# Double-buffering the gathered FFN slot rows: second `zs` buffer, split load semaphore, and re-placed loads and evacuations around rounds 0 and 1

A Trainium2 kernel in raw Bass, reviewed for correctness before it was run.

## The reference

~~~python
import numpy as np
import jax
import jax.numpy as jnp
def _softmax(x, axis=-1):
    return jax.nn.softmax(x, axis=axis)
def _gelu(x):
    return jax.nn.gelu(x, approximate=True)
def _silu(x):
    return jax.nn.silu(x)
def _sigmoid(x):
    return jax.nn.sigmoid(x)
def _layernorm(x, axis=-1, eps=1e-05):
    m = jnp.mean(x, axis=axis, keepdims=True)
    v = jnp.var(x, axis=axis, keepdims=True)
    return (x - m) / jnp.sqrt(v + eps)
def _scatter_add(tgt, idx, src, axis=0):
    return tgt.at[idx].add(src)
def _segment_sum(src, seg, n):
    return jax.ops.segment_sum(src, seg, n)
kernel_name = 'mk_audio_tower_d1_tok_audfeat512_r4_428c8b'
def setup_inputs(seed: int=0):
    np.random.seed(seed)
    _w = jnp.asarray
    def _rec_inputs():
        import jax
        import jax.numpy as jnp
        _rk = jax.random.key(seed)
        x = 7.22013e-05 + 1.00017 * jax.random.normal(jax.random.fold_in(_rk, 1), (16, 512, 128), jnp.float32)
        return x
    x = _rec_inputs()
    def _L0_tok_setup():
        import jax, jax.numpy as jnp
        import numpy as np
        PATCH_SIZES = [8, 16, 32]
        STRIDE_RATIO = 0.5
        CTX = 512
        NUM_FEATURES = 128
        D_MODEL = 128
        BATCH = 32
        def _n_patches(p):
            s = max(1, int(p * STRIDE_RATIO))
            return (CTX - p) // s + 1
        def _extract_patches(x, patch_size, stride):
            n = (x.shape[1] - patch_size) // stride + 1
            idx = jnp.arange(n)[:, None] * stride + jnp.arange(patch_size)[None, :]
            w = x[:, idx, :]
            return w.reshape(x.shape[0], n, patch_size * x.shape[2])
        def _forward(x, W0, b0, pos0, W1, b1, pos1, W2, b2, pos2, scale_emb):
            params = [(W0, b0, pos0), (W1, b1, pos1), (W2, b2, pos2)]
            outs = []
            for i, (p, (W, b, pos)) in enumerate(zip(PATCH_SIZES, params)):
                s = max(1, int(p * STRIDE_RATIO))
                pt = _extract_patches(x, p, s)
                y = jnp.einsum('bnk,dk->bnd', pt, W) + b
                n = pt.shape[1]
                y = y + pos[:, :n, :] + scale_emb[i]
                outs.append(y)
            return jnp.concatenate(outs, axis=1)
        key = jax.random.key(seed)
        ks = jax.random.split(key, 12)
        inp = {'x': jax.random.normal(ks[0], (BATCH, CTX, NUM_FEATURES), dtype=jnp.float32)}
        for i, p in enumerate(PATCH_SIZES):
            k_in = p * NUM_FEATURES
            n = _n_patches(p)
            inp[f'W{i}'] = jax.random.normal(ks[1 + 3 * i], (D_MODEL, k_in), dtype=jnp.float32) / np.sqrt(k_in)
            inp[f'b{i}'] = jax.random.normal(ks[2 + 3 * i], (D_MODEL,), dtype=jnp.float32) / np.sqrt(k_in)
            inp[f'pos{i}'] = 0.02 * jax.random.normal(ks[3 + 3 * i], (1, n, D_MODEL), dtype=jnp.float32)
        inp['scale_emb'] = jax.random.normal(ks[10], (len(PATCH_SIZES), D_MODEL), dtype=jnp.float32)
        return inp
    _L0_tok_all = _L0_tok_setup()
    _L0_tok_in = {k: v for k, v in _L0_tok_all.items() if k in ('W0', 'b0', 'pos0', 'W1', 'b1', 'pos1', 'W2', 'b2', 'pos2', 'scale_emb')}
    del _L0_tok_all
    def _L0_attn_setup():
        import jax, jax.numpy as jnp
        import numpy as np
        from math import sqrt
        key = jax.random.key(seed)
        k1, k2, k3, k4 = jax.random.split(key, 4)
        bs, N, D, H = (2, 1024, 128, 8)
        z = jax.random.normal(k1, (bs, N, D), dtype=jnp.float32)
        w_qkv = jax.random.normal(k2, (3 * D, D), dtype=jnp.float32) * (1.0 / sqrt(D))
        w_agg = jax.random.normal(k3, (D, D), dtype=jnp.float32) * (1.0 / sqrt(D))
        b_agg = jax.random.normal(k4, (D,), dtype=jnp.float32) * 0.01
        return {'z': z, 'w_qkv': w_qkv, 'w_agg': w_agg, 'b_agg': b_agg}
    _L0_attn_all = _L0_attn_setup()
    _L0_attn_in = {k: v for k, v in _L0_attn_all.items() if k in ('w_qkv', 'w_agg', 'b_agg')}
    del _L0_attn_all
    def _L0_ffn_setup():
        import jax, jax.numpy as jnp
        import numpy as np
        NUM_EXPERTS = 8
        TOP_K = 2
        key = jax.random.key(seed)
        k0, k1, k2, k3, k4 = jax.random.split(key, 5)
        sl, bs, hs, ffn = (512, 2, 128, 512)
        T = sl * bs
        x = jax.random.normal(k0, (sl, bs, hs), jnp.float32)
        expert_weights = jax.random.uniform(k1, (T, TOP_K), jnp.float32)
        expert_indices = jax.random.randint(k2, (T, TOP_K), 0, NUM_EXPERTS)
        w1 = jax.random.normal(k3, (NUM_EXPERTS, hs, ffn), jnp.float32) * hs ** (-0.5)
        w2 = jax.random.normal(k4, (NUM_EXPERTS, ffn, hs), jnp.float32) * ffn ** (-0.5)
        return dict(x=x, expert_weights=expert_weights, expert_indices=expert_indices, w1=w1, w2=w2)
    _L0_ffn_all = _L0_ffn_setup()
    _L0_ffn_in = {k: v for k, v in _L0_ffn_all.items() if k in ('expert_weights', 'expert_indices', 'w1', 'w2')}
    del _L0_ffn_all
    return {'x': x, 'L0_tok_W0': _L0_tok_in['W0'], 'L0_tok_b0': _L0_tok_in['b0'], 'L0_tok_pos0': _L0_tok_in['pos0'], 'L0_tok_W1': _L0_tok_in['W1'], 'L0_tok_b1': _L0_tok_in['b1'], 'L0_tok_pos1': _L0_tok_in['pos1'], 'L0_tok_W2': _L0_tok_in['W2'], 'L0_tok_b2': _L0_tok_in['b2'], 'L0_tok_pos2': _L0_tok_in['pos2'], 'L0_tok_scale_emb': _L0_tok_in['scale_emb'], 'L0_attn_w_qkv': _L0_attn_in['w_qkv'], 'L0_attn_w_agg': _L0_attn_in['w_agg'], 'L0_attn_b_agg': _L0_attn_in['b_agg'], 'L0_ffn_expert_weights': _L0_ffn_in['expert_weights'], 'L0_ffn_expert_indices': _L0_ffn_in['expert_indices'], 'L0_ffn_w1': _L0_ffn_in['w1'], 'L0_ffn_w2': _L0_ffn_in['w2']}
def reference(x, L0_tok_W0, L0_tok_b0, L0_tok_pos0, L0_tok_W1, L0_tok_b1, L0_tok_pos1, L0_tok_W2, L0_tok_b2, L0_tok_pos2, L0_tok_scale_emb, L0_attn_w_qkv, L0_attn_w_agg, L0_attn_b_agg, L0_ffn_expert_weights, L0_ffn_expert_indices, L0_ffn_w1, L0_ffn_w2):
    import jax
    import jax.numpy as jnp
    def _L0_tok_ref(x, W0, b0, pos0, W1, b1, pos1, W2, b2, pos2, scale_emb):
        import jax, jax.numpy as jnp
        import numpy as np
        PATCH_SIZES = [8, 16, 32]
        STRIDE_RATIO = 0.5
        CTX = 512
        NUM_FEATURES = 128
        D_MODEL = 128
        BATCH = 32
        def _n_patches(p):
            s = max(1, int(p * STRIDE_RATIO))
            return (CTX - p) // s + 1
        def _extract_patches(x, patch_size, stride):
            n = (x.shape[1] - patch_size) // stride + 1
            idx = jnp.arange(n)[:, None] * stride + jnp.arange(patch_size)[None, :]
            w = x[:, idx, :]
            return w.reshape(x.shape[0], n, patch_size * x.shape[2])
        def _forward(x, W0, b0, pos0, W1, b1, pos1, W2, b2, pos2, scale_emb):
            params = [(W0, b0, pos0), (W1, b1, pos1), (W2, b2, pos2)]
            outs = []
            for i, (p, (W, b, pos)) in enumerate(zip(PATCH_SIZES, params)):
                s = max(1, int(p * STRIDE_RATIO))
                pt = _extract_patches(x, p, s)
                y = jnp.einsum('bnk,dk->bnd', pt, W) + b
                n = pt.shape[1]
                y = y + pos[:, :n, :] + scale_emb[i]
                outs.append(y)
            return jnp.concatenate(outs, axis=1)
        return _forward(x, W0, b0, pos0, W1, b1, pos1, W2, b2, pos2, scale_emb)
    def _L0_attn_ref(z, w_qkv, w_agg, b_agg):
        import jax, jax.numpy as jnp
        import numpy as np
        from math import sqrt
        bs, N, D = z.shape
        H = 8
        Dh = D // H
        qkv = jnp.einsum('bnd,ed->bne', z, w_qkv).reshape(bs, N, 3, H, Dh)
        q, k, v = jnp.moveaxis(qkv, 2, 0)
        q = q.transpose(0, 2, 1, 3)
        k = k.transpose(0, 2, 1, 3)
        v = v.transpose(0, 2, 1, 3)
        scores = jnp.einsum('bhnd,bhmd->bhnm', q, k) / sqrt(Dh)
        attn = jax.nn.softmax(scores, axis=-1)
        sa = jnp.einsum('bhnm,bhmd->bhnd', attn, v)
        sa = sa.transpose(0, 2, 1, 3).reshape(bs, N, H * Dh)
        out = jnp.einsum('bnd,ed->bne', sa, w_agg) + b_agg
        return out
    def _L0_ffn_ref(x, expert_weights, expert_indices, w1, w2):
        import jax, jax.numpy as jnp
        import numpy as np
        NUM_EXPERTS = 8
        TOP_K = 2
        in_shape = x.shape
        hs = in_shape[-1]
        x_flat = x.reshape(-1, hs)
        T = x_flat.shape[0]
        flat_ids = expert_indices.reshape(-1)
        order = jnp.argsort(flat_ids)
        bin_ids = flat_ids[order]
        token_ids = order // TOP_K
        xg = x_flat[token_ids]
        y = jnp.zeros_like(xg)
        for e in range(NUM_EXPERTS):
            h = jax.nn.gelu(xg @ w1[e], approximate=False)
            y = jnp.where((bin_ids == e)[:, None], h @ w2[e], y)
        w = expert_weights.reshape(-1)[order][:, None]
        out = jnp.zeros((T, hs), x.dtype).at[token_ids].add(w * y)
        return out.reshape(in_shape)
    h = _L0_tok_ref(x, L0_tok_W0, L0_tok_b0, L0_tok_pos0, L0_tok_W1, L0_tok_b1, L0_tok_pos1, L0_tok_W2, L0_tok_b2, L0_tok_pos2, L0_tok_scale_emb)
    h = h + _L0_attn_ref(_layernorm(h, axis=-1), L0_attn_w_qkv, L0_attn_w_agg, L0_attn_b_agg)
    h = h + _L0_ffn_ref(_layernorm(h, axis=-1), L0_ffn_expert_weights, L0_ffn_expert_indices, L0_ffn_w1, L0_ffn_w2)
    return h
_drawn_inputs = setup_inputs
def setup_inputs(seed=0):
    import zlib
    import numpy as np
    out = dict(_drawn_inputs(seed))
    spreads = {}
    factors = {'L0_tok_b0': 3.687,
     'L0_tok_pos0': 6.07,
     'L0_tok_b1': 5.791,
     'L0_tok_pos1': 8.0,
     'L0_tok_b2': 8.0,
     'L0_tok_pos2': 8.0,
     'L0_attn_b_agg': 8.0}
    for name, (base, spread) in spreads.items():
        noise = np.random.default_rng([zlib.crc32(name.encode()), seed]).standard_normal(out[name].shape)
        drawn = base * np.exp(spread * noise) if base else spread * noise
        out[name] = jnp.asarray(drawn.astype(out[name].dtype))
    for name, factor in factors.items():
        out[name] = (out[name] * factor).astype(out[name].dtype)
    return out
~~~

## The kernel before

This version passed the check below.

Parts that the change does not touch are left out, as marked.

~~~python
from contextlib import ExitStack
import concourse.bass as bass
from concourse import mybir
F32 = mybir.dt.float32
F32R = mybir.dt.float32r
I32 = mybir.dt.int32
U32 = mybir.dt.uint32
ALU = mybir.AluOpType
ACT = mybir.ActivationFunctionType
AX_X = mybir.AxisListType.X
P = 128
BATCH, CTX = 16, 512
PATCHES = (8, 16, 32)
N_SCALE = tuple((CTX - p) // (p // 2) + 1 for p in PATCHES)
N_AT = (0, N_SCALE[0], N_SCALE[0] + N_SCALE[1])
N = sum(N_SCALE)
N0 = 104
N1 = N - N0
TILE_N = (N0, N1)
NE = N + 1
NB = -(-N // 32)
TAPS = sum(PATCHES)
TAP_AT = (0, PATCHES[0], PATCHES[0] + PATCHES[1])
GROUP = 8
GROUPS = BATCH // GROUP
HEADS, DH = 8, 16
HALF = HEADS // 2
EPS = 1e-5
PHASES = 4
T_FFN, TOP_K, EXPERTS, FFN = 1024, 2, 8, 512
FC = FFN // P
N_TILES = T_FFN * TOP_K // P + EXPERTS - 1
FFN_B = -(-T_FFN // N)
FJ = 2 * FFN_B
COLS = FJ * TOP_K
def ffn_rows(b, t):
    return max(0, min(TILE_N[t], T_FFN - N * b - N0 * t))
FFN_TILES = [(b, t) for b in range(FFN_B) for t in range(2) if ffn_rows(b, t)]
def table(b, t):
    return FFN_B * t + b
ROW = 132
ID, WEIGHT = P, P + 1
NO_TOKEN = 4096.0
E0 = 7
ROUND_TILES = (3, 3, 3, 3, 3, 3, 3, 2)
ROUNDS = len(ROUND_TILES)
ROUND = max(ROUND_TILES)
TILES_BEFORE = [sum(ROUND_TILES[:n]) for n in range(ROUNDS + 1)]
assert TILES_BEFORE[-1] == N_TILES
WT_PARTS = ((0, 2), (2, 4), (4, 6), (6, 8), (8, 16), (16, 24), (24, 32), (32, 40), (40, 48), (48, 56))
X_SUBS = (2, 2)
X_PARTS = (tuple((0, 0, ph, ph + 1) for ph in range(PHASES))
# ... lines 53 to 55 left out
UNITS = (unit(0, 0, 0, 4), unit(1, 0, 0, 4), unit(2, 0, 0, 8), unit(0, 0, 4, 4), unit(1, 0, 4, 4),
         unit(0, 1, 0, 4), unit(1, 1, 0, 8), unit(2, 1, 0, 8), unit(0, 1, 4, 4))
FIRST = 3
UNIT_AT = {0: 0, 1: 127, 2: 190}
PLAN = {-2: (0, 3, 11, 0, 0, 0), -1: (0, 4, 6, 0, 12, 12), 0: (16, 8, 0, 0, 7, 8), 1: (0, 5, 4, 0, 9, 6), 2: (0, 5, 5, 0, 9, 5),
        3: (0, 4, 5, 0, 16, 10), 4: (0, 8, 8, 0, 14, 6), 5: (0, 8, 8, 0, 12, 6), 6: (0, 5, 4, 0, 9, 6)}
PLACES = 6
MAX_ROW = (1, 3)
FIRST_ZEROS = 9
LAST_ZEROS = (3, 3)
FIRSTS = (0, 1, 2, 0)
SECOND = (1, 2, 0, 1)
C_IDENT, C_TRI, C_ONES, C_IOTA = 0, P, 2 * P, 3 * P
C_THR = C_IOTA + COLS * EXPERTS
C_LT = C_THR + P
C_TILE = C_LT + 64
C_IDS = C_TILE + N_TILES * EXPERTS
C_SEL = C_IDS + COLS
C_FREE = C_SEL + 2 * P
C_END = C_FREE + 1
# ... lines 76 to 86 left out
LEFT = [s for u in range(FIRST, len(UNITS)) for s in steps_of(u)]
# ... lines 88 to 99 left out
UNIT_ENDS = unit_ends()
# ... lines 101 to 110 left out
def build(nc, x0, x1, wt, pos, bias, wqkv, wagg, bagg, consts, ew, ei, w1, w2, z0, out):
    with ExitStack() as ctx:
        def sb(name, shape, dt=F32):
            return ctx.enter_context(nc.sbuf_tensor(name, shape, dt))
        def sem(name):
            return ctx.enter_context(nc.semaphore(name))
# ... lines 117 to 148 left out
        ew_sb = sb("ew_sb", [P, FJ, TOP_K])
        idx_u = sb("idx_u", [P, N_TILES], U32)
        ids_t = sb("ids_t", [P, FJ, TOP_K])
        same = sb("same", [P, FJ])
        same_id = sb("same_id", [P, FJ])
        same_w = sb("same_w", [P, FJ])
        ei_sb = sb("ei_sb", [P, FJ, TOP_K], I32)
        ei_f = sb("ei_f", [P, COLS])
        tiles_e = sb("tiles_e", [P, EXPERTS])
        lt_t = sb("lt_t", [P, EXPERTS, EXPERTS])
        base_e = sb("base_e", [P, EXPERTS])
        end_e = sb("end_e", [P, EXPERTS])
        base_s = sb("base_s", [P, EXPERTS])
        slot_f = sb("slot_f", [P, COLS])
        slot_u = sb("slot_u", [P, COLS], U32)
        te_f = sb("te_f", [P, N_TILES])
        te_i = sb("te_i", [P, N_TILES], I32)
        zero = sb("zero", [P, P])
        zs = sb("zs", [P, ROUND, ROW])
        slot_w = sb("slot_w", [P, N_TILES])
        stats2 = sb("stats2", [P, 2, 6])
        mv2 = sb("mv2", [P, 2, 2])
        var_eps2 = sb("var_eps2", [P, 2])
        rstd2 = sb("rstd2", [P, 2])
        z2 = sb("z2", [P, 2, 2, TOP_K, ROW])
        with nc.sbuf_tensor("counts", [P, 2, COLS, EXPERTS], F32) as counts, \
                nc.sbuf_tensor("onehot", [P, COLS, EXPERTS], F32) as onehot, \
                nc.sbuf_tensor("ahead0", [P, 16 + COLS, EXPERTS], F32) as ahead0, \
                nc.sbuf_tensor("ahead1", [P, 16 + COLS, EXPERTS], F32) as ahead1, \
                nc.sbuf_tensor("rank", [P, COLS, EXPERTS], F32) as rank, \
                nc.sbuf_tensor("cmp_t", [P, EXPERTS, 16], F32) as cmp_t, \
                nc.sbuf_tensor("te_t", [P, N_TILES, EXPERTS], F32) as te_t:
            pass
        ahead = (ahead0, ahead1)
        h1k = sb("h1k", [P, FFN_B, 2, P])
        h1 = sb("h1", [P, 2, 2, P])
        def x_shape(g):
            return [P, X_SUBS[g], PHASES, CTX // PHASES, GROUP // X_SUBS[g]]
        with nc.sbuf_tensor("x_raw0", x_shape(0), F32) as x_raw0, \
                nc.sbuf_tensor("x_hi0", x_shape(0), F32R) as x_hi0, \
                nc.sbuf_tensor("x_raw1", x_shape(1), F32) as x_raw1, \
                nc.sbuf_tensor("x_hi1", x_shape(1), F32R) as x_hi1, \
                nc.sbuf_tensor("w_raw", [P, TAPS, P], F32) as w_raw, \
                nc.sbuf_tensor("w_hi", [P, TAPS, P], F32R) as w_hi:
            pass
        with nc.sbuf_tensor("x_lo0", x_shape(0), F32R) as x_lo0, \
                nc.sbuf_tensor("x_gap0", x_shape(0), F32), \
                nc.sbuf_tensor("x_lo1", x_shape(1), F32R) as x_lo1, \
                nc.sbuf_tensor("x_gap1", x_shape(1), F32), \
                nc.sbuf_tensor("w_lo", [P, TAPS, P], F32R) as w_lo:
            pass
        x_raw, x_hi, x_lo = (x_raw0, x_raw1), (x_hi0, x_hi1), (x_lo0, x_lo1)
        w1_sb = sb("w1_sb", [P, EXPERTS, FFN])
        w2_sb = sb("w2_sb", [P, EXPERTS, FC, P])
        w1_now = sb("w1_now", [P, ROUND, FFN])
        w2_now = sb("w2_now", [P, ROUND, FC, P])
        hidT = sb("hidT", [P, ROUND, FC, P])
        zsT = sb("zsT", [P, ROUND, P])
        y_sb = sb("y_sb", [P, 2, ROUND, P])
        nmaxT = sb("nmaxT", [P, NE], F32R)
        sel_r = sb("sel_r", [P, 2, P], F32R)
        s_ps = ctx.enter_context(nc.psum_tensor("s_ps", [P, 4, 512], F32))
        m_ps = ctx.enter_context(nc.psum_tensor("m_ps", [P, 3, 512], F32))
        e_ps = ctx.enter_context(nc.psum_tensor("e_ps", [P, 512], F32))
        last_probs = w1_sb[:].rearrange("p e f -> p (e f)")[:, 0:2 * HALF * 2 * NE].rearrange(
            "p (b t u n) -> p b t u n", b=2, t=HALF, u=2)
        def q_hi(b):
            return pair_a[:, b % 2, :, 0]
        def k_a(b):
            return pair_a[:, b % 2, :, 1]
        def q_lo(b):
            return pair_b[:, b % 2, :, 1]
        def k_b(b):
            return pair_b[:, b % 2, :, 0]
        def qk_ps():
            return m_ps[:, 0, 0:2 * N].rearrange("p (w n) -> p w n", w=2)
        def agg_bank(b):
            return e_ps[:, 2 * P:4 * P] if b == BATCH - 2 else m_ps[:, 0, 2 * P:4 * P]
        def pair_of(banks):
            return m_ps[:, 1:3] if banks == 2 else s_ps[:, 2 * banks:2 * banks + 2]
        z_dram = nc.dram_tensor("z_slots", (N_TILES * P, ROW), F32, kind="Internal").ap()
        rows = out.rearrange("b n d -> (b n) d")
        ident = c_sb[:, C_IDENT:C_IDENT + P]
        consts_in, small_in = sem("consts_in"), sem("small_in")
        wqkv_in, agg_in = sem("wqkv_in"), sem("agg_in")
        idx_in, ew_in = sem("idx_in"), sem("ew_in")
        x_in = [sem(f"x_in{m}") for m in range(len(X_PARTS))]
        wt_in = [sem(f"wt_in{s}") for s in range(len(WT_PARTS))]
        w1_in, w2_in = sem("w1_in"), sem("w2_in")
        zero_set, z_cleared = sem("zero_set"), sem("z_cleared")
# ... lines 239 to 242 left out
        x_hi_ready, x_lo_ready = sem("x_hi_ready"), sem("x_lo_ready")
        tok_done, hT_ready = sem("tok_done"), sem("hT_ready")
        h_turned, h_ready = sem("h_turned"), sem("h_ready")
        stats_ready, mv_ready = sem("stats_ready"), sem("mv_ready")
        eps_added, rstd_ready, hb_ready = sem("eps_added"), sem("rstd_ready"), sem("hb_ready")
        z_ready, z_turned, zT_ready = sem("z_ready"), sem("z_turned"), sem("zT_ready")
        qk_done, v_done = sem("qk_done"), sem("v_done")
        qk_hi_ready, qk_lo_ready, v_ready = sem("qk_hi_ready"), sem("qk_lo_ready"), sem("v_ready")
        qk_placed = [sem(f"qk_placed{i}") for i in range(2)]
        units_set, max_in = sem("units_set"), sem("max_in")
        s1_done, max_ready = sem("s1_done"), sem("max_ready")
        max_half, max_placed, nmaxT_ready = sem("max_half"), sem("max_placed"), sem("nmaxT_ready")
        s2_done, probs_ready = sem("s2_done"), sem("probs_ready")
        pv_done, o_raw_ready, o_tok_ready = sem("pv_done"), sem("o_raw_ready"), sem("o_tok_ready")
        rden_ready, o_ready, oT_ready = sem("rden_ready"), sem("o_ready"), sem("oT_ready")
        agg_done, h1_ready = sem("agg_done"), sem("h1_ready")
        stored = [sem(f"stored{i}") for i in range(2)]
        route = sem("route")
        onehot_ready, counted, counts_ready, routed = (
            sem("onehot_ready"), sem("counted"), sem("counts_ready"), sem("routed"))
        stats2_ready, mv2_ready = sem("stats2_ready"), sem("mv2_ready")
        eps2_added, rstd2_ready, z2_ready = sem("eps2_added"), sem("rstd2_ready"), sem("z2_ready")
        z2_twice, idx_ready, slot_w_ready = sem("z2_twice"), sem("idx_ready"), sem("slot_w_ready")
        scattered = [sem(f"scattered{i}") for i in range(2)]
        zs_in, zs_turned, zsT_ready = sem("zs_in"), sem("zs_turned"), sem("zsT_ready")
        w1_ready, w2_ready, hid_done, hidT_ready = sem("w1_ready"), sem("w2_ready"), sem("hid_done"), sem("hidT_ready")
        y_done, y_ready = sem("y_done"), sem("y_ready")
        y_last = sem("y_last")
        y_out = [sem(f"y_out{i}") for i in range(2)]
        first_stored, pairs_ready = sem("first_stored"), sem("pairs_ready")
        block = ctx.enter_context(nc.Block())
        @block.sync
        def _(sp):
            def load_wt(n):
                lo, hi = WT_PARTS[n]
                sp.dma_start(w_raw[:, lo:hi], wt[:, lo:hi]).then_inc(wt_in[n], 16)
            def load_x(m):
                g, sub, p0, p1 = X_PARTS[m]
                sp.dma_start(x_raw[g][:, sub, p0:p1], x_of[g][:, sub, p0:p1]).then_inc(x_in[m], 16)
            for m in range(PHASES):
                load_x(m)
            load_wt(4)
            load_wt(5)
            load_x(4)
            load_x(5)
            for n in range(6, len(WT_PARTS)):
                load_wt(n)
            sp.dma_start(comb[:], pos).then_inc(small_in, 16)
            sp.dma_start(bias_sb[:], bias).then_inc(small_in, 16)
            sp.dma_start(ei_sb[:], ei).then_inc(idx_in, 16)
            sp.dma_start(c_sb[:], consts).then_inc(consts_in, 16)
            sp.dma_start(wqkv_sb[:].rearrange("p w n -> p (w n)"), wqkv.rearrange("p w n -> p (w n)")).then_inc(wqkv_in, 16)
            sp.dma_start(bagg_sb[:], bagg).then_inc(agg_in, 16)
# ... lines 296 to 302 left out
            def load_experts(lo, hi):
                sp.wait_ge(tok_done, units_for(GROUP - 1))
                sp.dma_start(w1_sb[:, lo:hi], w1[lo:hi].rearrange("e h f -> h e f")).then_inc(w1_in, 16)
                sp.dma_start(w2_sb[:, lo:hi], w2[lo:hi].rearrange("e (c p) d -> p e c d", p=P)).then_inc(w2_in, 16)
# ... lines 307 to 317 left out
                    place(b, pair_a, 0, u, slice(0, 2))
                sp.wait_ge(qk_lo_ready, b + 1)
                for u in range(2):
                    place(b, pair_a, 1, u, slice(0, 4, 3))
                if b:
                    for u in range(2):
                        place(b, pair_b, 0, u, slice(1, 3))
            def store_h1k(b):
                sp.wait_ge(h1_ready, b + 1)
                sp.dma_start(out[b][0:N0, :], h1k[0:N0, b, 0, :]).then_inc(first_stored, 16)
                sp.dma_start(out[b][N0:N, :], h1k[0:N1, b, 1, :]).then_inc(first_stored, 16)
            def store_h1(b):
                sp.wait_ge(h1_ready, b + 1)
                sp.dma_start(out[b][0:N0, :], h1[0:N0, b % 2, 0, :]).then_inc(stored[b % 2], 16)
                if b == BATCH - 1:
                    return
                sp.dma_start(out[b][N0:N, :], h1[0:N1, b % 2, 1, :]).then_inc(stored[b % 2], 16)
            def load_zs(n):
                if n:
                    sp.wait_ge(zs_turned, n)
                    sp.wait_ge(idx_ready, n)
                    sp.wait_ge(slot_w_ready, n)
                sp.dma_start(zs[:, 0:ROUND_TILES[n], :],
                             z_dram[TILES_BEFORE[n] * P:TILES_BEFORE[n + 1] * P, :].rearrange("(i p) d -> p i d", p=P)
                             ).then_inc(zs_in, 16)
            for c in range(-1, BATCH + 1):
                n = c - E0
                if n == 0:
                    load_zs(1)
                if c + 1 < BATCH:
                    place_qk(c + 1)
                if 1 <= c <= EXPERTS // 2:
                    load_experts(2 * c - 2, 2 * c)
                if n == -1:
                    for i in range(2):
                        sp.wait_ge(scattered[i], 16 * TOP_K * len([b for b, t in FFN_TILES if b % 2 == i]))
                    load_zs(0)
                if 0 <= n < ROUNDS - 2:
                    load_zs(n + 2)
                if 0 < c <= FFN_B:
                    store_h1k(c - 1)
                if FFN_B < c < BATCH - 1:
                    store_h1(c - 1)
                elif c == BATCH:
                    store_h1(c - 2)
                    store_h1(c - 1)
            for i in range(2):
                sp.wait_ge(y_out[i], 16 * sum(ROUND_TILES[i::2]))
                sp.wait_ge(stored[i], 32 * len([b for b in range(FFN_B, BATCH) if b % 2 == i]))
        @block.gpsimd
        def _(pool):
            g = nc.gpsimd
            g.memset(zero[:], 0.0).then_inc(zero_set, 1)
            g.memset(eps_t[:], EPS)
            g.memset(mhalf_t[:], -0.5)
            g.memset(qk[:, :, N:NE].bitcast(F32), 0.0)
# ... lines 374 to 399 left out
            def two_rows(b):
# ... lines 401 to 407 left out
                ids = ids_t[:].rearrange("p (t b) k -> p t b k", t=2)
                g.tensor_copy(z[:, :, :, ID], ids[:, :, b, :]).then_inc(z2_twice, 1)
                weights = ew_sb[:].rearrange("p (t b) k -> p t b k", t=2)
                g.tensor_copy(z[:, :, :, WEIGHT], weights[:, :, b, :]).then_inc(z2_twice, 1)
                pool.wait_ge(z2_twice, 3 * b + 3)
            def scatter(b, t, k):
                n, col = ffn_rows(b, t), table(b, t) * TOP_K + k
                g.indirect_dma_start(
                    z_dram, bass.IndirectOffsetOnAxis(ap=slot_u[0:n, col:col + 1], axis=0),
                    z2[0:n, b % 2, t, k, :], None).then_inc(scattered[b % 2], 16)
            def lo_x(m):
                g_, sub, p0, p1 = X_PARTS[m]
# ... lines 420 to 427 left out
            def scatter_y(n, i):
# ... lines 429 to 432 left out
                else:
                    pool.wait_ge(y_ready, TILES_BEFORE[n] + i + 1)
                if i == 0:
                    pool.wait_ge(idx_ready, n + 1)
                if i:
                    pool.wait_ge(y_out[n % 2], 16 * (sum(ROUND_TILES[n % 2:n:2]) + i))
                elif n:
                    pool.wait_ge(y_out[(n - 1) % 2], 16 * sum(ROUND_TILES[(n - 1) % 2:n:2]))
                else:
                    pool.wait_ge(first_stored, 32 * FFN_B)
                    pool.wait_ge(stored[FFN_B % 2], 32)
                at = TILES_BEFORE[n] + i
                g.indirect_dma_start(rows, bass.IndirectOffsetOnAxis(ap=idx_u[:, at:at + 1], axis=0),
                                     y_sb[:, n % 2, i, :], None, compute_op=ALU.add).then_inc(y_out[n % 2], 16)
            def fetch_w1(n, lo, hi):
                if not 0 <= n < ROUNDS:
                    return
                for i in range(lo, min(hi, ROUND_TILES[n])):
                    e = pool.value_load(te_i[0:1, TILES_BEFORE[n] + i:TILES_BEFORE[n] + i + 1],
                                        min_val=0, max_val=EXPERTS - 1)
                    if n:
                        pool.wait_ge(hid_done, TILES_BEFORE[n - 1] + i + 1)
                    g.tensor_copy(w1_now[:, i, :],
                                  w1_sb[:, bass.ds(e, 1), :].rearrange("p a f -> p (a f)")).then_inc(w1_ready, 1)
# ... lines 457 to 466 left out
            for c in range(-2, BATCH):
                n, b = c - E0, c - 2
                if n == 0:
                    pool.wait_ge(w1_in, 16 * EXPERTS // 2)
                    pool.wait_ge(tok_done, len(UNITS))
                    fetch_w1(0, 0, ROUND)
                paced = c < BATCH - 1
# ... lines 474 to 519 left out
        def _(act):
# ... lines 521 to 550 left out
            def half_nmaxT_copy(b):
                act.wait_ge(max_placed, b + 1)
                s.copy(nmaxT[0:64], e_ps[0:64, 0:NE]).then_inc(max_half, 1)
            def o_raw_copy(b):
                act.wait_ge(pv_done, b + 1)
# ... lines 556 to 559 left out
            def weigh_y(n):
# ... lines 561 to 563 left out
                if n >= 2:
                    act.wait_ge(y_out[n % 2], 16 * sum(ROUND_TILES[n % 2:n:2]))
                act.wait_ge(slot_w_ready, n + 1)
                for i in range(ROUND_TILES[n]):
                    at = TILES_BEFORE[n] + i
                    s.activation(y_sb[:, n % 2, i, :], e_ps[:, i * P:(i + 1) * P], ACT.Copy,
                                 scale=slot_w[:, at:at + 1]).then_inc(y_ready, 1)
            def last_y(i):
                n, at = ROUNDS - 1, TILES_BEFORE[ROUNDS - 1] + i
                act.wait_ge(y_done, ROUNDS)
                if i == 0:
                    act.wait_ge(y_out[n % 2], 16 * sum(ROUND_TILES[n % 2:n:2]))
                    act.wait_ge(slot_w_ready, n + 1)
                s.activation(y_sb[:, n % 2, i, :], e_ps[:, i * P:(i + 1) * P], ACT.Copy,
                             scale=slot_w[:, at:at + 1]).then_inc(y_last, 1)
            def last_exps(b):
                act.wait_ge(w1_ready, N_TILES)
# ... lines 581 to 587 left out
            def gelu(n, i):
                if not (0 <= n < ROUNDS and i < ROUND_TILES[n]):
                    return
                act.wait_ge(hid_done, TILES_BEFORE[n] + i + 1)
                s.activation(hidT[:, i].rearrange("p c s -> p (c s)"), e_ps[:] if i % 2 else m_ps[:, 1, :],
                             ACT.Gelu).then_inc(hidT_ready, 1)
            def first_zsT_copy():
                act.wait_ge(zs_turned, 1)
                m = ROUND_TILES[0]
                s.copy(zsT[:, 0:m, :].rearrange("p i s -> p (i s)"), e_ps[:, 0:m * P]).then_inc(zsT_ready, 1)
            def load_table(func):
                s.activation(warm[func][:], c_sb[:, C_ONES:C_ONES + 1], func)
# ... lines 600 to 678 left out
        def _(dve):
            v = nc.vector
            v.memset(m_ps[:], 0.0).then_inc(psum_set, 1)
            def hT_evac(u):
                scale, g, pieces = UNITS[u]
                bank = s_ps[:, u] if u <= FIRST else e_ps
                dve.wait_ge(tok_done, u + 1)
                at = 0
                for i, (first, n, b0, nb) in enumerate(pieces):
# ... lines 688 to 712 left out
            def prepare_consts():
                dve.wait_ge(consts_in, 16)
                v.tensor_copy(ident_r[:], ident).then_inc(consts_r, 1)
            def prepare_comb():
                dve.wait_ge(small_in, 32)
# ... lines 718 to 760 left out
            def route_slots():
# ... lines 762 to 769 left out
                v.tensor_copy(slot_u[:], slot_f[:])
                v.tensor_scalar(te_i[:], te_f[:], float(EXPERTS - 1), None, ALU.min).then_inc(routed, 1)
            def late_h_copy(b):
                dve.wait_ge(h_turned, b + 1)
# ... lines 774 to 824 left out
            def nmaxT_copy(b):
                dve.wait_ge(max_placed, b + 2)
                v.tensor_copy(nmaxT[64:P], e_ps[64:P, 0:NE]).then_inc(nmaxT_ready, 1)
            def turn(b):
                dve.wait_ge(o_raw_ready, b + 1)
# ... lines 830 to 879 left out
                    v.bn_stats(stats2[:, t, :], h1k[:, b, t, :]).then_inc(stats2_ready, 1)
                dve.wait_ge(stats2_ready, 2 * b + 2)
                for t in range(2):
                    v.bn_aggr(mv2[:, t, :], stats2[:, t, :]).then_inc(mv2_ready, 1)
            def ffn_z(b):
                dve.wait_ge(rstd2_ready, b + 1)
                if b >= 2:
                    dve.wait_ge(scattered[b % 2], 16 * TOP_K * 2 * (b // 2))
                for t in range(2):
                    v.tensor_scalar(z2[:, b % 2, t, 0, 0:P], h1k[:, b, t, :], mv2[:, t, 0:1], rstd2[:, t:t + 1],
                                    ALU.subtract, ALU.mult).then_inc(z2_ready, 1)
            def zsT_evac(n):
                if not 0 <= n < ROUNDS:
                    return
                m = ROUND_TILES[n]
                dve.wait_ge(zs_turned, n + 1)
                if n:
                    v.tensor_copy(zsT[:, 0:m, :].rearrange("p i s -> p (i s)"), e_ps[:, 0:m * P]).then_inc(zsT_ready, 1)
                v.tensor_copy(slot_w[:, TILES_BEFORE[n]:TILES_BEFORE[n + 1]], zs[:, 0:m, WEIGHT]).then_inc(slot_w_ready, 1)
                v.tensor_scalar(idx_u[:, TILES_BEFORE[n]:TILES_BEFORE[n + 1]], zs[:, 0:m, ID], c_sb[:, C_FREE:C_FREE + 1], None,
                                ALU.min).then_inc(idx_ready, 1)
            for m in range(PHASES):
                lo_x(m)
                lo_w(m)
            lo_w(4)
            lo_w(5)
            lo_x(4)
            lo_x(5)
            for n in range(6, len(WT_PARTS)):
                lo_w(n)
            prepare_comb()
            hT_evac(0)
            prepare_consts()
            set_units()
            route_onehot()
            hT_evac(1)
            route_ahead()
            route_tiles()
            hT_evac(2)
            for c in range(-2, BATCH + 1):
                n = c - E0
                if (c - 1, 1) in UNIT_ENDS:
                    hT_evac(UNIT_ENDS[(c - 1, 1)])
                if c == BATCH - 1:
                    last_maxima(c)
                elif 0 <= c < BATCH:
                    maxima(c, 0)
                if c == 0:
                    v_copy(0)
                if 0 <= c - 2 < FFN_B:
                    ffn_z(c - 2)
                if 0 < n < ROUNDS:
                    turn(c - 1)
                if 0 <= c < BATCH - 1:
                    maxima(c, 1)
                if n == 0:
                    zsT_evac(0)
                if c == BATCH:
                    last_norm(c - 1)
                    residual(c - 2)
                    last_residual(c - 1)
                    continue
                if c == BATCH - 1:
                    nmaxT_copy(c)
                elif c >= -1:
                    qk_low(c + 1)
                    if c >= 0:
                        take_max(c)
                if (c, 0) in UNIT_ENDS:
                    hT_evac(UNIT_ENDS[(c, 0)])
                if n >= 0:
                    zsT_evac(n + 1)
                if c - 1 >= 0 and not 0 < n < ROUNDS:
                    turn(c - 1)
                if c == BATCH - 1:
                    last_pads(c)
                if c - 1 >= 0:
                    norm(c - 1)
                if n >= 0 and c + 2 < BATCH:
                    late_h_copy(c + 2)
                if c + 2 < BATCH:
                    ln_stats(c + 2)
                if c == -2:
                    route_pairs()
                if c == 0:
                    route_slots()
                if c + 2 < BATCH and n <= 0:
                    ln_z(c + 2)
                if c == -2:
                    route_ends()
                if n == 2:
                    v.tensor_copy(sel_r[:].rearrange("p u n -> p (u n)"), c_sb[:, C_SEL:C_FREE]).then_inc(consts_r, 1)
                if 0 < c + 1 < BATCH:
                    v_copy(c + 1)
# ... lines 974 to 980 left out
        def _(pe):
            def tok(u, k, i, c):
                scale, g, pieces = UNITS[u]
                part = [n for n, (lo, hi) in enumerate(WT_PARTS) if lo == tap_at(scale, c)]
                if part and k == 0:
# ... lines 986 to 1007 left out
                if (u, k, i, c) == steps_of(u)[-1]:
                    mm.then_inc(tok_done, 1)
            def tok_waits(u, k, i, c):
                scale, g, pieces = UNITS[u]
# ... lines 1012 to 1032 left out
            def h_turn(b):
# ... lines 1034 to 1037 left out
                if 0 <= n < ROUNDS:
                    pe.wait_ge(hidT_ready, TILES_BEFORE[n] + (ROUND_TILES[n] - 1) // 2 * 2 + 1)
                h = hT[:, b // GROUP, b % GROUP]
                pe.transpose(m_ps[0:N0, 1, 0:P], h[:, 0:N0], ident)
                pe.transpose(m_ps[0:N1, 1, P:2 * P], h[:, N0:N], ident).then_inc(h_turned, 1)
            def z_turn(b):
                pe.wait_ge(z_ready, b * 2 + 2)
                pe.transpose(m_ps[:, 2, 0:N0], z_sb[0:N0, 0, :], ident[0:N0, 0:N0])
                pe.transpose(m_ps[:, 2, N0:N], z_sb[0:N1, 1, :], ident[0:N1, 0:N1]).then_inc(z_turned, 1)
            def project_qk(b):
                pe.wait_ge(zT_ready, b + 1)
# ... lines 1049 to 1052 left out
                for w in range(2):
                    mm = pe.matmul(m_ps[:, 0, w * N:(w + 1) * N], wqkv_sb[:, w, :], zT[:], start=True, stop=True)
                mm.then_inc(qk_done, 1)
            def project_v(b):
                pe.wait_ge(qk_lo_ready, b + 1)
# ... lines 1058 to 1067 left out
            def s1(b, blk):
# ... lines 1069 to 1076 left out
                for u in range(2):
                    four(s_ps, q_hi(b), k_a(b), blk, u, True, False)
                    mm = four(s_ps, q_lo(b), k_b(b), blk, u, False, True)
                mm.then_inc(s1_done, 1)
            def s1_pair(b, i):
                f, blk = divmod(i, 2)
# ... lines 1083 to 1093 left out
                for u in range(2):
                    four(dst, q_hi(b), k_a(b), blk, u, True, False, heads)
                    mm = four(dst, q_lo(b), k_b(b), blk, u, False, True, heads)
                mm.then_inc(s1_done, 1)
            def place_pair(b, f):
                pe.wait_ge(max_ready, 4 * b + 2 + 2 * f)
                if f == 0:
                    pe.wait_ge(y_last, ROUND_TILES[-1])
                for blk in range(2):
                    n = TILE_N[blk]
                    w = N0 if blk == 0 else NE - N0
                    mm = pe.matmul(e_ps[64 * f:64 * f + 64, N0 * blk:N0 * blk + w],
                                   nmax[0:n, blk, 2 * f:2 * f + 2].rearrange("p t r -> p (t r)").bitcast(F32),
                                   ident[0:n, 0:w], start=True, stop=True)
                mm.then_inc(max_placed, 1)
            def s2_pair_products(b, i):
                f, blk = divmod(i, 2)
# ... lines 1111 to 1118 left out
            def s2_pair_maxima(b, i):
# ... lines 1120 to 1126 left out
                for u in range(2):
                    for t in range(2):
                        rs = slice(32 * (2 * f + t), 32 * (2 * f + t) + 32)
                        mm = pe.matmul(dst[0:n, t, u * NE:(u + 1) * NE], sel_r[rs, u, 0:n], nmaxT[rs, :],
                                       start=False, stop=(u == 1))
                mm.then_inc(s2_done, 1)
            def place_max(b):
                pe.wait_ge(max_ready, b * 4 + 4)
                pe.wait_ge(zT_ready, b + 2)
                for blk in range(2):
                    n = TILE_N[blk]
                    w = N0 if blk == 0 else NE - N0
                    mm = pe.matmul(m_ps[:, 2, N0 * blk:N0 * blk + w], nmax[0:n, blk].rearrange("p t r -> p (t r)"),
                                   ident_r[0:n, 0:w], start=True, stop=True)
                mm.then_inc(max_placed, 1)
            def s2(b, blk):
                if blk == 0:
# ... lines 1144 to 1149 left out
                for u in range(2):
                    mm = four(s_ps, k_b(b), q_max, blk, u, False, u == 1)
                mm.then_inc(s2_done, 1)
            def pv(b, rs=range(2)):
                pe.wait_ge(probs_ready, b * 4 + 4)
# ... lines 1155 to 1157 left out
                for r in rs:
                    for blk in range(2):
                        n = TILE_N[blk]
                        for t in range(HALF):
                            mm = pe.matmul(m_ps[32 * t:32 * t + 32, 0, r * N:(r + 1) * N],
                                           v_aug[0:n, b % 2, blk, HALF * r + t, :],
                                           probs[0:n, blk, t, r, 0:N], start=(blk == 0), stop=(blk == 1))
                if rs[-1] == 1:
                    mm.then_inc(pv_done, 1)
            def last_pv(b, blk):
                pe.wait_ge(probs_ready, b * 4 + 3 + blk)
# ... lines 1169 to 1172 left out
                for r in range(2):
                    for t in range(HALF):
                        mm = pe.matmul(m_ps[32 * t:32 * t + 32, r, 0:N], v_aug[0:n, b % 2, blk, HALF * r + t, :],
                                       last_probs[0:n, blk, t, r, 0:N], start=(blk == 0), stop=(blk == 1))
                    if blk:
                        mm.then_inc(pv_done, 1)
            def aggregate(b):
                pe.wait_ge(oT_ready, b + 1)
                bank = agg_bank(b)
                if b + 1 < BATCH - 1:
                    pe.wait_ge(qk_lo_ready, b + 3)
                else:
                    pe.wait_ge(max_half, 1)
                    pe.wait_ge(nmaxT_ready, 1)
                pe.matmul(bank[0:N0, 0:P], o_T[:, 0:N0], wagg_sb[:], start=True, stop=True)
                pe.matmul(bank[0:N1, P:2 * P], o_T[:, N0:N], wagg_sb[:], start=True, stop=True).then_inc(agg_done, 1)
            def last_aggregate(b):
                pe.wait_ge(oT_ready, b + 1)
                pe.wait_ge(probs_ready, 4 * b + 4)
                pe.matmul(s_ps[0:N0, 0, 0:P], o_T[:, 0:N0], wagg_sb[:], start=True, stop=True).then_inc(agg_done, 1)
                pe.matmul(s_ps[0:N1, 1, 0:P], o_T[:, N0:N], wagg_sb[:], start=True, stop=True).then_inc(agg_done, 1)
            def zs_turn(n):
                if not 0 <= n < ROUNDS:
                    return
                pe.wait_ge(zs_in, 16 * (n + 1))
                if n:
                    pe.wait_ge(hidT_ready, TILES_BEFORE[n - 1] + 2)
                else:
                    pe.wait_ge(hT_ready, len(UNITS))
                    pe.wait_ge(w2_in, 16 * EXPERTS // 2)
                for i in range(ROUND_TILES[n]):
                    mm = pe.transpose(e_ps[:, i * P:(i + 1) * P], zs[:, i, 0:P], ident)
                mm.then_inc(zs_turned, 1)
            def hidden(n, i):
                if not (0 <= n < ROUNDS and i < ROUND_TILES[n]):
                    return
                pe.wait_ge(zsT_ready, n + 1)
                pe.wait_ge(w1_ready, TILES_BEFORE[n] + i + 1)
                if i == 0:
                    pe.wait_ge(h_ready, min(E0 + n + 2, BATCH))
                elif i == 1:
                    if n:
                        pe.wait_ge(y_ready, TILES_BEFORE[n])
                else:
                    pe.wait_ge(hidT_ready, TILES_BEFORE[n] + i - 1)
                for c in range(FC):
                    mm = pe.matmul((e_ps if i % 2 else m_ps[:, 1])[:, c * P:(c + 1) * P],
                                   w1_now[:, i, c * P:(c + 1) * P], zsT[:, i, :], start=True, stop=True)
                mm.then_inc(hid_done, 1)
            def down(n, lo, hi):
                if not 0 <= n < ROUNDS:
                    return
                for i in range(lo, min(hi, ROUND_TILES[n])):
                    pe.wait_ge(w2_ready, TILES_BEFORE[n] + i + 1)
                    if i == 0:
                        pe.wait_ge(hidT_ready, TILES_BEFORE[n + 1])
                        pe.wait_ge(zsT_ready, min(n + 2, ROUNDS))
                    for c in range(FC):
                        mm = pe.matmul(e_ps[:, i * P:(i + 1) * P], hidT[:, i, c, :],
                                       w2_now[:, i, c, :],
                                       start=(c == 0), stop=(c == FC - 1))
                    if i == ROUND_TILES[n] - 1:
                        mm.then_inc(y_done, 1)
            pe.wait_ge(zero_set, 1)
            for _ in range(FIRST_ZEROS):
                pe.matmul(e_ps[:, 0:P], zero[:], zero[:], start=True, stop=True)
            for u in range(FIRST):
                for s in steps_of(u):
# ... lines 1241 to 1330 left out
def constants(np):
# ... lines 1332 to 1335 left out
    c[:, C_IOTA:C_IOTA + COLS * EXPERTS] = np.tile(np.arange(EXPERTS), COLS)
    c[:, C_THR:C_THR + P] = np.tile(np.arange(16) * P, EXPERTS)
# ... lines 1338 to 1358 left out
def kernel(**inputs):
# ... lines 1360 to 1385 left out
    aps = [nc.dram_tensor(k, v.shape, mybir.dt.from_np(v.dtype), kind="ExternalInput").ap() for k, v in arrays.items()]
    out = nc.dram_tensor("out", (BATCH, N, P), F32, kind="ExternalOutput").ap()
# ... lines 1388 to 1391 left out
~~~

## The change

The change gives the FFN rounds two buffers for the rows read back from `z_slots`, so the load of round n+1 need not wait until round n has been transposed and its ids and weights copied out. The second buffer lies over memory that the tokenizer no longer needs, and its first load waits for the last tokenizer unit. Each buffer has its own load semaphore. Rounds 0 and 1 are now fetched together, round 1 one iteration earlier than before, and the vector engine copies out round 0's ids and weights after the `qk_low` and `take_max` work of the attention path.

~~~diff
--- before.py
+++ after.py
@@ -163,9 +163,9 @@
         slot_u = sb("slot_u", [P, COLS], U32)
         te_f = sb("te_f", [P, N_TILES])
         te_i = sb("te_i", [P, N_TILES], I32)
         zero = sb("zero", [P, P])
-        zs = sb("zs", [P, ROUND, ROW])
+        zs0 = sb("zs0", [P, ROUND, ROW])
         slot_w = sb("slot_w", [P, N_TILES])
         stats2 = sb("stats2", [P, 2, 6])
         mv2 = sb("mv2", [P, 2, 2])
         var_eps2 = sb("var_eps2", [P, 2])
@@ -204,8 +204,9 @@
         w2_now = sb("w2_now", [P, ROUND, FC, P])
         hidT = sb("hidT", [P, ROUND, FC, P])
         zsT = sb("zsT", [P, ROUND, P])
         y_sb = sb("y_sb", [P, 2, ROUND, P])
+        zs = (zs0, sb("zs1", [P, ROUND, ROW]))
         nmaxT = sb("nmaxT", [P, NE], F32R)
         sel_r = sb("sel_r", [P, 2, P], F32R)
         s_ps = ctx.enter_context(nc.psum_tensor("s_ps", [P, 4, 512], F32))
         m_ps = ctx.enter_context(nc.psum_tensor("m_ps", [P, 3, 512], F32))
@@ -263,9 +264,10 @@
         stats2_ready, mv2_ready = sem("stats2_ready"), sem("mv2_ready")
         eps2_added, rstd2_ready, z2_ready = sem("eps2_added"), sem("rstd2_ready"), sem("z2_ready")
         z2_twice, idx_ready, slot_w_ready = sem("z2_twice"), sem("idx_ready"), sem("slot_w_ready")
         scattered = [sem(f"scattered{i}") for i in range(2)]
-        zs_in, zs_turned, zsT_ready = sem("zs_in"), sem("zs_turned"), sem("zsT_ready")
+        zs_turned, zsT_ready = sem("zs_turned"), sem("zsT_ready")
+        zs_in = [sem(f"zs_in{i}") for i in range(2)]
         w1_ready, w2_ready, hid_done, hidT_ready = sem("w1_ready"), sem("w2_ready"), sem("hid_done"), sem("hidT_ready")
         y_done, y_ready = sem("y_done"), sem("y_ready")
         y_last = sem("y_last")
         y_out = [sem(f"y_out{i}") for i in range(2)]
@@ -332,27 +334,28 @@
                 if b == BATCH - 1:
                     return
                 sp.dma_start(out[b][N0:N, :], h1[0:N1, b % 2, 1, :]).then_inc(stored[b % 2], 16)
             def load_zs(n):
-                if n:
-                    sp.wait_ge(zs_turned, n)
-                    sp.wait_ge(idx_ready, n)
-                    sp.wait_ge(slot_w_ready, n)
-                sp.dma_start(zs[:, 0:ROUND_TILES[n], :],
+                if n == 1:
+                    sp.wait_ge(tok_done, len(UNITS))
+                elif n >= 2:
+                    sp.wait_ge(zs_turned, n - 1)
+                    sp.wait_ge(idx_ready, n - 1)
+                    sp.wait_ge(slot_w_ready, n - 1)
+                sp.dma_start(zs[n % 2][:, 0:ROUND_TILES[n], :],
                              z_dram[TILES_BEFORE[n] * P:TILES_BEFORE[n + 1] * P, :].rearrange("(i p) d -> p i d", p=P)
-                             ).then_inc(zs_in, 16)
+                             ).then_inc(zs_in[n % 2], 16)
             for c in range(-1, BATCH + 1):
                 n = c - E0
-                if n == 0:
-                    load_zs(1)
                 if c + 1 < BATCH:
                     place_qk(c + 1)
                 if 1 <= c <= EXPERTS // 2:
                     load_experts(2 * c - 2, 2 * c)
                 if n == -1:
                     for i in range(2):
                         sp.wait_ge(scattered[i], 16 * TOP_K * len([b for b, t in FFN_TILES if b % 2 == i]))
                     load_zs(0)
+                    load_zs(1)
                 if 0 <= n < ROUNDS - 2:
                     load_zs(n + 2)
                 if 0 < c <= FFN_B:
                     store_h1k(c - 1)
@@ -894,10 +897,10 @@
                 m = ROUND_TILES[n]
                 dve.wait_ge(zs_turned, n + 1)
                 if n:
                     v.tensor_copy(zsT[:, 0:m, :].rearrange("p i s -> p (i s)"), e_ps[:, 0:m * P]).then_inc(zsT_ready, 1)
-                v.tensor_copy(slot_w[:, TILES_BEFORE[n]:TILES_BEFORE[n + 1]], zs[:, 0:m, WEIGHT]).then_inc(slot_w_ready, 1)
-                v.tensor_scalar(idx_u[:, TILES_BEFORE[n]:TILES_BEFORE[n + 1]], zs[:, 0:m, ID], c_sb[:, C_FREE:C_FREE + 1], None,
+                v.tensor_copy(slot_w[:, TILES_BEFORE[n]:TILES_BEFORE[n + 1]], zs[n % 2][:, 0:m, WEIGHT]).then_inc(slot_w_ready, 1)
+                v.tensor_scalar(idx_u[:, TILES_BEFORE[n]:TILES_BEFORE[n + 1]], zs[n % 2][:, 0:m, ID], c_sb[:, C_FREE:C_FREE + 1], None,
                                 ALU.min).then_inc(idx_ready, 1)
             for m in range(PHASES):
                 lo_x(m)
                 lo_w(m)
@@ -931,10 +934,8 @@
                 if 0 < n < ROUNDS:
                     turn(c - 1)
                 if 0 <= c < BATCH - 1:
                     maxima(c, 1)
-                if n == 0:
-                    zsT_evac(0)
                 if c == BATCH:
                     last_norm(c - 1)
                     residual(c - 2)
                     last_residual(c - 1)
@@ -946,8 +947,10 @@
                     if c >= 0:
                         take_max(c)
                 if (c, 0) in UNIT_ENDS:
                     hT_evac(UNIT_ENDS[(c, 0)])
+                if n == 0:
+                    zsT_evac(0)
                 if n >= 0:
                     zsT_evac(n + 1)
                 if c - 1 >= 0 and not 0 < n < ROUNDS:
                     turn(c - 1)
@@ -1193,16 +1196,16 @@
                 pe.matmul(s_ps[0:N1, 1, 0:P], o_T[:, N0:N], wagg_sb[:], start=True, stop=True).then_inc(agg_done, 1)
             def zs_turn(n):
                 if not 0 <= n < ROUNDS:
                     return
-                pe.wait_ge(zs_in, 16 * (n + 1))
+                pe.wait_ge(zs_in[n % 2], 16 * (n // 2 + 1))
                 if n:
                     pe.wait_ge(hidT_ready, TILES_BEFORE[n - 1] + 2)
                 else:
                     pe.wait_ge(hT_ready, len(UNITS))
                     pe.wait_ge(w2_in, 16 * EXPERTS // 2)
                 for i in range(ROUND_TILES[n]):
-                    mm = pe.transpose(e_ps[:, i * P:(i + 1) * P], zs[:, i, 0:P], ident)
+                    mm = pe.transpose(e_ps[:, i * P:(i + 1) * P], zs[n % 2][:, i, 0:P], ident)
                 mm.then_inc(zs_turned, 1)
             def hidden(n, i):
                 if not (0 <= n < ROUNDS and i < ROUND_TILES[n]):
                     return
~~~

## The check

The check is the build for the chip, then a run in the instruction-level simulator with its race detector on. The run must end, and the outputs must be finite and agree with the reference within bounds. The ways it can end:

A. it passes
B. a data race: two accesses to the same memory (SBUF, PSUM or DRAM) that nothing orders, a PSUM bank conflict among them
C. a semaphore race: a wait that different increments can meet, or an increment or clear that is not ordered with a wait and can change what the wait sees
D. deadlock or hang: instructions wait on each other for ever, whether the build finds the cycle, the simulator stops, or the run times out
E. NaN or inf turns up in an output or on the way
F. wrong values: finite, but they differ from the reference by more than the check allows
G. a read of memory that was never written or still holds another tile's data, or an access out of bounds
H. the build refuses the kernel: no space, an operand or instruction that the hardware rules do not allow, or a check of the builder such as low-precision accumulation
I. the chip stops the program with an error

## The review, before the run

**Where `zs1` lies.** This is the riskiest point, because `zs1` is allocated after the `with ...: pass` blocks and so overlays tokenizer memory.
- From the common base, `x_raw0`, `x_hi0`, `x_raw1` and `x_hi1` take 16 KiB each, so `x_hi1` spans 48–64 KiB. `w_raw` starts at 64 KiB.
- The later tensors are `w1_sb` 16, `w2_sb` 16, `w1_now` 6, `w2_now` 6, `hidT` 6, `zsT` 1.5 and `y_sb` 3 KiB. `zs1` (3·132·4 = 1584 B) therefore occupies about 54.5–56.05 KiB, wholly inside `x_hi1`.
- `nmaxT` and `sel_r` slide up and end near 57.9 KiB, still inside `x_hi1`. They were there before, and are first written long after tokenizing. The peak of the overlay (120 KiB) does not grow.

**First write of `zs1`.** `load_zs(1)` waits `tok_done, len(UNITS)`, which is 9. `tok_done` rises once per unit on its last step, so 9 means every group-1 matmul reading `x_hi1` is done. The hi writers and the lo subtractions come before `tok_done` 9 through `x_hi_ready` and `x_lo_ready`. `zs0` keeps private memory, so `load_zs(0)` needs no such wait.

**Reuse of the buffers.** Round n overwrites what round n-2 used. PE reads are covered by `zs_turned, n - 1`, and the two DVE reads by `idx_ready, n - 1` and `slot_w_ready, n - 1`. Counts are one per round, so n-1 means rounds 0 to n-2 have finished. For n=2 the wait is for 1, which is round 0. Correct.

**Semaphore counts.** `zs_in[0]` takes rounds 0, 2, 4, 6 and `zs_in[1]` takes 1, 3, 5, 7. PE waits `16 * (n // 2 + 1)`: 16, 16, 32, 32, up to 64. Load n follows `zs_turned >= n-1`, which follows PE's wait on load n-2, so two loads never share a semaphore in flight. Rounds 0 and 1 do overlap, but on separate semaphores. All eight loads are issued: 0 and 1 at c=6, then `load_zs(n + 2)` for n=0..5.

**DRAM source.** Both early loads follow the SP waits on `scattered` (192 and 128), so every scatter into `z_dram` has landed.

**Orderings that used to come through `zs_in`.** Formerly `zs_turn(n)` knew that `zsT_evac(n-1)` had finished.
- The `e_ps` read in that evacuation is still covered, because `hidden(n-1, ·)` waits `zsT_ready, n`.
- The gelu read of `e_ps` is covered by `hidT_ready, TILES_BEFORE[n - 1] + 2`.
- The `weigh_y` read is covered by the `y_ready` wait in `hidden(n-1, 1)`.
- `zsT` is overwritten only after `zs_turned`, which PE raises after the earlier hidden matmuls.

**Deadlock on SP.** At c=6 SP now blocks for `tok_done` 9 before `store_h1(5)` and `place_qk(8)`. `PLAN` ends at c=6, and PE work there needs `place_qk(6)`, which SP issues first. `stored[1]` for batch 5 is needed only by later reuse of `h1`, by `scatter_y` and by SP's own wait at the end. No cycle found.

**Deadlock on DVE.** `zsT_evac(0)` moves behind `qk_low(8)` and `take_max(7)`. For round 0 it produces only `slot_w` and `idx_u`, since ACT makes `zsT` in `first_zsT_copy`. The consumers are `load_zs(2)`, `weigh_y(0)` and `scatter_y(0)`. `down(0)` already waits `zsT_ready` 2, from `zsT_evac(1)`, so `weigh_y(0)` was never earlier. SP at c=7 runs `place_qk(8)`, then `load_zs(2)`, which matches the DVE order.

**Indices and numerics.** PE and DVE both use `zs[n % 2]`. The last round loads two tiles and reads two. No arithmetic changes.

**Least trusted place.** The `tok_done` wait on SP at c=6, since parts of the PE schedule are not shown. An unshown use of the old `zs` or scalar `zs_in` would stop the build, but none is visible.

Chances: A 0.88, B 0.04, C 0.01, D 0.03, E 0.005, F 0.01, G 0.005, H 0.015, I 0.005.

Forecast: A

## The result

The version passed the check. It also gave the right result on a Trainium2 chip.

## An earlier try

An earlier version of this change failed with a semaphore race:

~~~text
SemaphoreRace: PE (I-4119) waits for semaphore $191 zs_in >= 16, which can be met by SP (I-176) (incremented it to 16) and also by SP (I-178) (incremented it to 32): on hardware the wait may pass after either.
~~~

From that version to this one:

~~~diff
--- before.py
+++ after.py
@@ -259,19 +259,20 @@
         agg_done, h1_ready = sem("agg_done"), sem("h1_ready")
         stored = [sem(f"stored{i}") for i in range(2)]
         route = sem("route")
         onehot_ready, counted, counts_ready, routed = (
             sem("onehot_ready"), sem("counted"), sem("counts_ready"), sem("routed"))
         stats2_ready, mv2_ready = sem("stats2_ready"), sem("mv2_ready")
         eps2_added, rstd2_ready, z2_ready = sem("eps2_added"), sem("rstd2_ready"), sem("z2_ready")
         z2_twice, idx_ready, slot_w_ready = sem("z2_twice"), sem("idx_ready"), sem("slot_w_ready")
         scattered = [sem(f"scattered{i}") for i in range(2)]
-        zs_in, zs_turned, zsT_ready = sem("zs_in"), sem("zs_turned"), sem("zsT_ready")
+        zs_turned, zsT_ready = sem("zs_turned"), sem("zsT_ready")
+        zs_in = [sem(f"zs_in{i}") for i in range(2)]
         w1_ready, w2_ready, hid_done, hidT_ready = sem("w1_ready"), sem("w2_ready"), sem("hid_done"), sem("hidT_ready")
         y_done, y_ready = sem("y_done"), sem("y_ready")
         y_last = sem("y_last")
         y_out = [sem(f"y_out{i}") for i in range(2)]
         first_stored, pairs_ready = sem("first_stored"), sem("pairs_ready")
         block = ctx.enter_context(nc.Block())
         @block.sync
         def _(sp):
             def load_wt(n):
@@ -336,19 +337,19 @@
             def load_zs(n):
                 if n == 1:
                     sp.wait_ge(tok_done, len(UNITS))
                 elif n >= 2:
                     sp.wait_ge(zs_turned, n - 1)
                     sp.wait_ge(idx_ready, n - 1)
                     sp.wait_ge(slot_w_ready, n - 1)
                 sp.dma_start(zs[n % 2][:, 0:ROUND_TILES[n], :],
                              z_dram[TILES_BEFORE[n] * P:TILES_BEFORE[n + 1] * P, :].rearrange("(i p) d -> p i d", p=P)
-                             ).then_inc(zs_in, 16)
+                             ).then_inc(zs_in[n % 2], 16)
             for c in range(-1, BATCH + 1):
                 n = c - E0
                 if c + 1 < BATCH:
                     place_qk(c + 1)
                 if 1 <= c <= EXPERTS // 2:
                     load_experts(2 * c - 2, 2 * c)
                 if n == -1:
                     for i in range(2):
                         sp.wait_ge(scattered[i], 16 * TOP_K * len([b for b, t in FFN_TILES if b % 2 == i]))
@@ -1190,19 +1191,19 @@
                 pe.matmul(bank[0:N1, P:2 * P], o_T[:, N0:N], wagg_sb[:], start=True, stop=True).then_inc(agg_done, 1)
             def last_aggregate(b):
                 pe.wait_ge(oT_ready, b + 1)
                 pe.wait_ge(probs_ready, 4 * b + 4)
                 pe.matmul(s_ps[0:N0, 0, 0:P], o_T[:, 0:N0], wagg_sb[:], start=True, stop=True).then_inc(agg_done, 1)
                 pe.matmul(s_ps[0:N1, 1, 0:P], o_T[:, N0:N], wagg_sb[:], start=True, stop=True).then_inc(agg_done, 1)
             def zs_turn(n):
                 if not 0 <= n < ROUNDS:
                     return
-                pe.wait_ge(zs_in, 16 * (n + 1))
+                pe.wait_ge(zs_in[n % 2], 16 * (n // 2 + 1))
                 if n:
                     pe.wait_ge(hidT_ready, TILES_BEFORE[n - 1] + 2)
                 else:
                     pe.wait_ge(hT_ready, len(UNITS))
                     pe.wait_ge(w2_in, 16 * EXPERTS // 2)
                 for i in range(ROUND_TILES[n]):
                     mm = pe.transpose(e_ps[:, i * P:(i + 1) * P], zs[n % 2][:, i, 0:P], ident)
                 mm.then_inc(zs_turned, 1)
             def hidden(n, i):
~~~

## Why

The change takes away an ordering that one semaphore relied on, and supplies a new one.

**The load semaphores.** Before, `load_zs(1)` waited `zs_turned, 1`. PE raises that in `zs_turn(0)`, after its own wait for 16, so only one load was in flight at a time and one `zs_in` sufficed. Now rounds 0 and 1 are both issued at c = 6, with only the `tok_done` wait between them and none for round 0's load.

The earlier try kept the single semaphore and failed: "PE (I-4119) waits for semaphore $191 zs_in >= 16, which can be met by SP (I-176) (incremented it to 16) and also by SP (I-178) (incremented it to 32)". The first two increments of `zs_in` come from `load_zs(0)` and `load_zs(1)`, and a wait for 16 is `zs_turn(0)`. The page "DMA: Bandwidth & Descriptors" of the Trainium skill gives the hardware reason: a DMA's 16 arrives as up to 16 separate steps, so a later DMA can fill the count before an earlier one has landed.

The only difference from that try to the passing version is the pair of `zs_in` semaphores, used as `zs_in[n % 2]`, and PE's `16 * (n // 2 + 1)`, so those two runs decide this point. Loads n-2 and n still share a semaphore. Load n waits `zs_turned, n - 1`, which `zs_turn(n-2)` raises only after its own wait, so each wait has one load that can meet it.

Keeping the old count would have hung the kernel (not run). With `16 * (n + 1)` kept on the split semaphores, PE at `zs_turn(1)` would want 32 on `zs_in[1]`. Only `load_zs(3)` brings that, and it stands at c = 8 behind a wait for `zs_turned` 2, which `zs_turn(1)` raises.

**The overlaid buffer.** `zs1` comes after 54.5 KiB of tensors that start where the tokenizer block started. If the allocator stacks as the `with` blocks suggest, it falls inside `x_hi1` (48–64 KiB). In the lo layout those bytes are `x_gap1`, which has no handle.

The last readers of `x_hi1` are the group-1 token matmuls, and `sp.wait_ge(tok_done, len(UNITS))` waits for all nine units. `zs0` stays outside the overlay, so `load_zs(0)` needs no such wait. Dropping the wait for round 1 would, as far as the printed code shows, leave its load unordered with those reads (not run).

**Reuse.** `load_zs(n)` overwrites what round n-2 left. The readers are PE's transposes and two DVE instructions, and the waits on `zs_turned`, `idx_ready` and `slot_w_ready` at `n - 1` cover rounds 0 to n-2. A threshold of `n - 2` would let round 2 overwrite round 0 unread (not run).

**Orderings that went through the old load wait.** `zs_turn(n)` used to imply that `zsT_evac(n-1)` was over. For `e_ps` this still holds, since `hidden(n-1, i)` waits `zsT_ready, n` earlier on PE. The gelu read is covered by `hidT_ready, TILES_BEFORE[n - 1] + 2`.

**No hang.** DVE now runs `zsT_evac(0)` after `qk_low(8)`, `take_max(7)` and any `hT_evac` due at `(c, 0)`. Round 0's `zsT` is made by ACT in `first_zsT_copy`, so the first hidden products do not wait for that DVE step. `hidden(0, 0)` needs `h_ready` 9, while `late_h_copy(9)`, which follows on DVE in that trip, concerns the tenth batch; the change leaves the order of `zsT_evac(1)` and `late_h_copy(9)` as it was.

**Not settled.** The PE schedule and `UNIT_ENDS` are partly left out, so the absence of a cycle around the new `tok_done` wait rests on the run having ended. Both runs of the change had that wait and the move of `zsT_evac(0)`, so neither was tried alone, and no timing is shown.

## On a chip

This version keeps the increments of rounds 0 and 1 apart by separate semaphores, and the chip result was right. The piecewise increments rest on the skill page on DMA; how closely the simulator models them is not shown.

## The review in hindsight

The forecast was right. The step that decided it is "Load n follows `zs_turned >= n-1`, which follows PE's wait on load n-2, so two loads never share a semaphore in flight. Rounds 0 and 1 do overlap, but on separate semaphores." That is exactly the point on which the earlier try failed and this version passes.

The overlay was also worked out with sizes, placing `zs1` in `x_hi1` and tying its first write to `tok_done` 9. The orderings lost with the old load wait were looked for and closed one by one.

The deadlock part is thinner. For the moved `zsT_evac(0)` it followed the consumers of `slot_w` and `idx_u`, which are what the move affects. It did not mention the `h_ready` wait in `hidden(n, 0)` against `late_h_copy` later in the same DVE trip, but `zsT_evac(1)` stood before `late_h_copy(9)` in the old version too, and the printed counts, 9 against the tenth batch, fit. The clearance of the SP wait leaned on a PE schedule that is partly left out, and the review named it as the least trusted place.

## What to carry to other kernels

When a second buffer lets two DMAs be in flight, check whether their semaphore was safe only because the old single buffer kept them apart. Give each slot its own semaphore, and recount the waits per slot: `16 * (n // 2 + 1)`, not `16 * (n + 1)`. Then, where waits count the DMAs on a slot's semaphore one at a time, check that the next one is issued only after the previous one is known to have landed, as here because the consumer has passed its wait for it.
